# Start-up of the first batch: mixing-weight preparation split over two engines and two half-sized stages, with the first batch's attention stages reordered

A Trainium2 kernel in raw Bass, reviewed for correctness before it was run.

## The reference

~~~python
import numpy as np
import jax
import jax.numpy as jnp
def _softmax(x, axis=-1):
    return jax.nn.softmax(x, axis=axis)
def _gelu(x):
    return jax.nn.gelu(x, approximate=True)
def _silu(x):
    return jax.nn.silu(x)
def _sigmoid(x):
    return jax.nn.sigmoid(x)
def _layernorm(x, axis=-1, eps=1e-05):
    m = jnp.mean(x, axis=axis, keepdims=True)
    v = jnp.var(x, axis=axis, keepdims=True)
    return (x - m) / jnp.sqrt(v + eps)
def _scatter_add(tgt, idx, src, axis=0):
    return tgt.at[idx].add(src)
def _segment_sum(src, seg, n):
    return jax.ops.segment_sum(src, seg, n)
kernel_name = 'mk_vit_tower_d1_tok_img1024_r4_7b8331'
def setup_inputs(seed: int=0):
    np.random.seed(seed)
    _w = jnp.asarray
    def _rec_inputs():
        import jax
        import jax.numpy as jnp
        _rk = jax.random.key(seed)
        x = -0.000125008 + 0.999885 * jax.random.normal(jax.random.fold_in(_rk, 1), (8, 512, 256, 4), jnp.float32)
        return x
    x = _rec_inputs()
    def _L0_tok_setup():
        import jax, jax.numpy as jnp
        import numpy as np
        key = jax.random.key(seed)
        k1, k2, k3 = jax.random.split(key, 3)
        B, H, I, O, Dp1 = (4, 512, 256, 256, 4)
        x = jax.random.normal(k1, (B, H, I, Dp1), dtype=jnp.float32)
        weight = 0.1 * jax.random.normal(k2, (O, Dp1), dtype=jnp.float32)
        weighted_sum = 0.1 * jax.random.normal(k3, (O, I), dtype=jnp.float32)
        return {'x': x, 'weight': weight, 'weighted_sum': weighted_sum}
    _L0_tok_all = _L0_tok_setup()
    _L0_tok_in = {k: v for k, v in _L0_tok_all.items() if k in ('weight', 'weighted_sum')}
    del _L0_tok_all
    def _L0_attn_setup():
        import jax, jax.numpy as jnp
        import numpy as np
        B, S, D = (2, 512, 256)
        H = 16
        HD = D // H
        SCALE = HD ** (-0.5)
        EPS = 1e-12
        def _rope_sin_cos(length, half, dtype):
            positions = jnp.arange(length, dtype=dtype)
            freqs = jnp.arange(half, dtype=dtype)
            inv_freq = 1.0 / 2500 ** (freqs / max(1, half))
            theta = jnp.einsum('s,f->sf', positions, inv_freq)
            return (jnp.sin(theta)[None, None], jnp.cos(theta)[None, None])
        def _rotate(x, sin, cos):
            x_even = x[..., 0::2]
            x_odd = x[..., 1::2]
            r_even = x_even * cos - x_odd * sin
            r_odd = x_even * sin + x_odd * cos
            return jnp.stack([r_even, r_odd], axis=-1).reshape(x.shape)
        key = jax.random.key(seed)
        k1, k2, k3 = jax.random.split(key, 3)
        tokens = jax.random.normal(k1, (B, S, D), dtype=jnp.float32)
        qkv_w = jax.random.normal(k2, (3 * D, D), dtype=jnp.float32) * D ** (-0.5)
        qkv_b = jnp.zeros((3 * D,), dtype=jnp.float32)
        out_w = jax.random.normal(k3, (D, D), dtype=jnp.float32) * D ** (-0.5)
        out_b = jnp.zeros((D,), dtype=jnp.float32)
        return {'tokens': tokens, 'qkv_w': qkv_w, 'qkv_b': qkv_b, 'out_w': out_w, 'out_b': out_b}
    _L0_attn_all = _L0_attn_setup()
    _L0_attn_in = {k: v for k, v in _L0_attn_all.items() if k in ('qkv_w', 'qkv_b', 'out_w', 'out_b')}
    del _L0_attn_all
    def _L0_ffn_setup():
        import jax, jax.numpy as jnp
        import numpy as np
        B, S, D, H, E = (4, 512, 256, 1024, 8)
        THRESHOLD = 0.5
        key = jax.random.key(seed)
        ks = jax.random.split(key, 7)
        s_in = 1.0 / np.sqrt(D)
        s_h = 1.0 / np.sqrt(H)
        return {'x': jax.random.normal(ks[0], (B, S, D), dtype=jnp.float32), 'Wg': jax.random.uniform(ks[1], (D, E), jnp.float32, -s_in, s_in), 'bg': jax.random.uniform(ks[2], (E,), jnp.float32, -s_in, s_in), 'W1': jax.random.uniform(ks[3], (E, D, H), jnp.float32, -s_in, s_in), 'b1': jax.random.uniform(ks[4], (E, H), jnp.float32, -s_in, s_in), 'W2': jax.random.uniform(ks[5], (E, H, D), jnp.float32, -s_h, s_h), 'b2': jax.random.uniform(ks[6], (E, D), jnp.float32, -s_h, s_h)}
    _L0_ffn_all = _L0_ffn_setup()
    _L0_ffn_in = {k: v for k, v in _L0_ffn_all.items() if k in ('Wg', 'bg', 'W1', 'b1', 'W2', 'b2')}
    del _L0_ffn_all
    return {'x': x, 'L0_tok_weight': _L0_tok_in['weight'], 'L0_tok_weighted_sum': _L0_tok_in['weighted_sum'], 'L0_attn_qkv_w': _L0_attn_in['qkv_w'], 'L0_attn_qkv_b': _L0_attn_in['qkv_b'], 'L0_attn_out_w': _L0_attn_in['out_w'], 'L0_attn_out_b': _L0_attn_in['out_b'], 'L0_ffn_Wg': _L0_ffn_in['Wg'], 'L0_ffn_bg': _L0_ffn_in['bg'], 'L0_ffn_W1': _L0_ffn_in['W1'], 'L0_ffn_b1': _L0_ffn_in['b1'], 'L0_ffn_W2': _L0_ffn_in['W2'], 'L0_ffn_b2': _L0_ffn_in['b2']}
def reference(x, L0_tok_weight, L0_tok_weighted_sum, L0_attn_qkv_w, L0_attn_qkv_b, L0_attn_out_w, L0_attn_out_b, L0_ffn_Wg, L0_ffn_bg, L0_ffn_W1, L0_ffn_b1, L0_ffn_W2, L0_ffn_b2):
    import jax
    import jax.numpy as jnp
    def _L0_tok_ref(x, weight, weighted_sum):
        import jax, jax.numpy as jnp
        import numpy as np
        return jnp.einsum('bhid,oi,od->bho', x, weighted_sum, weight)
    def _L0_attn_ref(tokens, qkv_w, qkv_b, out_w, out_b):
        import jax, jax.numpy as jnp
        import numpy as np
        B, S, D = (2, 512, 256)
        H = 16
        HD = D // H
        SCALE = HD ** (-0.5)
        EPS = 1e-12
        def _rope_sin_cos(length, half, dtype):
            positions = jnp.arange(length, dtype=dtype)
            freqs = jnp.arange(half, dtype=dtype)
            inv_freq = 1.0 / 2500 ** (freqs / max(1, half))
            theta = jnp.einsum('s,f->sf', positions, inv_freq)
            return (jnp.sin(theta)[None, None], jnp.cos(theta)[None, None])
        def _rotate(x, sin, cos):
            x_even = x[..., 0::2]
            x_odd = x[..., 1::2]
            r_even = x_even * cos - x_odd * sin
            r_odd = x_even * sin + x_odd * cos
            return jnp.stack([r_even, r_odd], axis=-1).reshape(x.shape)
        batch, length, _ = tokens.shape
        qkv = tokens @ qkv_w.T + qkv_b
        qkv = qkv.reshape(batch, length, 3, H, HD)
        qkv = jnp.transpose(qkv, (0, 3, 1, 2, 4))
        q, k, v = (qkv[..., 0, :], qkv[..., 1, :], qkv[..., 2, :])
        sin, cos = _rope_sin_cos(length, HD // 2, q.dtype)
        q = _rotate(q, sin, cos)
        k = _rotate(k, sin, cos)
        q = q / jnp.maximum(jnp.linalg.norm(q, axis=-1, keepdims=True), EPS)
        k = k / jnp.maximum(jnp.linalg.norm(k, axis=-1, keepdims=True), EPS)
        scores = jnp.einsum('bhqd,bhkd->bhqk', q, k) * SCALE
        attn = jax.nn.softmax(scores, axis=-1)
        out = jnp.einsum('bhqk,bhkd->bhqd', attn, v)
        out = jnp.transpose(out, (0, 2, 1, 3)).reshape(batch, length, D)
        return out @ out_w.T + out_b
    def _L0_ffn_ref(x, Wg, bg, W1, b1, W2, b2):
        import jax, jax.numpy as jnp
        import numpy as np
        B, S, D, H, E = (4, 512, 256, 1024, 8)
        THRESHOLD = 0.5
        b, s, d = x.shape
        x_flat = x.reshape(-1, d)
        probs = jax.nn.sigmoid(x_flat @ Wg + bg)
        mask = (probs > THRESHOLD).astype(x_flat.dtype)
        weights = probs * mask
        h = jax.nn.relu(jnp.einsum('td,edh->eth', x_flat, W1) + b1[:, None, :])
        expert_out = jnp.einsum('eth,ehd->etd', h, W2) + b2[:, None, :]
        combined = jnp.einsum('te,etd->td', weights, expert_out)
        return combined.reshape(b, s, d)
    h = _L0_tok_ref(x, L0_tok_weight, L0_tok_weighted_sum)
    h = h + _L0_attn_ref(_layernorm(h, axis=-1), L0_attn_qkv_w, L0_attn_qkv_b, L0_attn_out_w, L0_attn_out_b)
    h = h + _L0_ffn_ref(_layernorm(h, axis=-1), L0_ffn_Wg, L0_ffn_bg, L0_ffn_W1, L0_ffn_b1, L0_ffn_W2, L0_ffn_b2)
    return h
_drawn_inputs = setup_inputs
def setup_inputs(seed=0):
    import zlib
    import numpy as np
    out = dict(_drawn_inputs(seed))
    spreads = {'L0_attn_qkv_b': (0.0, 0.1), 'L0_attn_out_b': (0.0, 0.1)}
    factors = {}
    for name, (base, spread) in spreads.items():
        noise = np.random.default_rng([zlib.crc32(name.encode()), seed]).standard_normal(out[name].shape)
        drawn = base * np.exp(spread * noise) if base else spread * noise
        out[name] = jnp.asarray(drawn.astype(out[name].dtype))
    for name, factor in factors.items():
        out[name] = (out[name] * factor).astype(out[name].dtype)
    return out
~~~

## The kernel before

This version passed the check below.

Parts that the change does not touch are left out, as marked.

~~~python
from contextlib import ExitStack
import concourse.bass as bass
from concourse import mybir
F32 = mybir.dt.float32
F32R = mybir.dt.float32r
F16 = mybir.dt.float16
I32 = mybir.dt.int32
ALU = mybir.AluOpType
ACT = mybir.ActivationFunctionType
AX = mybir.AxisListType
P = 128
BATCHES = 8
TOKENS = 512
TT = TOKENS // P
D = 256
DK = D // P
TAPS = 4
XK = D * TAPS // P
HEADS = 16
HD = D // HEADS
GROUPS = HEADS // 4
QKV = 3 * D
EXPERTS = 8
HIDDEN = 1024
HM = HIDDEN // P
CHUNKS = EXPERTS * HM
LAG = 3
HBUFS = 4
UNITS = GROUPS * TT
LN_EPS = 1e-5
NORM_EPS = 1e-12
SCORE_SCALE = HD ** -0.5
ONE_BITS = 127 << 23
EXPONENT = 0x7F800000
RSQRT_GUESS = 0x5F3759DF
TOP = 2.0 ** 14
FLOOR = 2.0 ** -40
def attention_order(alone=False):
    steps = []
    for t in range(TT):
        steps += [(MIX[t - 1] - 0.05 if t else 0.3, "split", t), (MIX[t], "mix", t),
                  (9.0 + 1.5 * t, "ln1_turn", t), (10.55 + 1.5 * t, "qkv", t), (10.6 + 1.5 * t, "rotate", t),
                  (17.1 + 1.5 * t, "unit", t), (18.6 + 1.5 * t, "stack", t), (20 + 1.5 * t, "qk_turn", t)]
    steps += [(6.8, "ln1", 0), (13.65, "qk_norm", 0), (15.8, "qk_norm", 1)]
    if alone:
        order = ["ln1_turn 0", "ln1_turn 1", "qkv 0", "rotate 0", "ln1_turn 2", "qkv 1", "rotate 1", "qk_norm 0",
                 "unit 0", "ln1_turn 3", "qkv 2", "stack 0", "rotate 2", "unit 1", "qk_turn 0", "qkv 3", "stack 1",
                 "rotate 3", "qk_turn 1", "qk_norm 1", "unit 2", "stack 2", "unit 3", "qk_turn 2", "stack 3",
                 "qk_turn 3"]
        places = {name: 8 + 0.1 * k for k, name in enumerate(order)}
        steps = [(places.get(f"{stage} {n}", at), stage, n) for at, stage, n in steps]
    first = 25.6
    for n in range(2 * UNITS):
        steps.append((first + PACE * n, "scores", n))
    for u in range(UNITS):
        steps.append((first + PACE * (2 * u + 3) + 0.1, "weigh", u))
    for g in range(GROUPS):
        steps += [(first + PACE * (8 * (g + 1) + 1) + 0.15, "out_copy", g),
                  (first + PACE * (8 * (g + 1) + 3) + 0.2, "out_turn", g)]
    tail = first + PACE * (2 * UNITS + 4) + 1
    for t in range(TT):
        steps += [(tail + t, "att_turn", t), (tail + t + 1.1, "project", t), (tail + 7.6 + 0.8 * t, "ln2_turn", t),
# ... lines 63 to 67 left out
PACE = 0.66
MIX = [2.1, 3.5, 4.9, 6.3]
PIECES = 4
def bodies():
# ... lines 72 to 80 left out
    def merge(waiting, hand, done=0):
        waiting, order = sorted(waiting, key=lambda s: s[0]), []
        for c in range(CHUNKS + LAG):
            if c < CHUNKS:
                if c >= done:
                    order.append(("f1", c))
                if c == HM // 2:
                    order.append(("hand_acc", 0))
                while waiting and waiting[0][0] < c + 0.5:
                    order.append(waiting.pop(0)[1:])
            else:
                while waiting:
                    order.append(waiting.pop(0)[1:])
                if hand and c == CHUNKS:
                    order.append(("hand_x", 0))
            if c >= LAG:
                order.append(("f2", c - LAG))
                if (c - LAG) % HM == HM - 1:
                    order.append(("acc", (c - LAG) // HM))
            while waiting and waiting[0][0] < c + 1:
                order.append(waiting.pop(0)[1:])
        return order
    between = {("split", 2): [("projections", 0)],
               ("scores", 3): [("maxima", 0), ("maxima", 1), ("reduce", 0), ("scales", 0)],
               ("scores", 7): [("parts", 0)], ("scores", 11): [("parts", 1)],
               ("scores", 15): [("parts", 2)], ("scores", 19): [("parts", 3)],
               ("scores", 31): [("maxima", 2), ("maxima", 3), ("reduce", 1), ("scales", 1)],
               ("logits", TT - 1): [("hand_x", 0), ("f1", 0)],
               ("gates", 0): [("f1", 1)]}
    first = []
    for step in attention_order(alone=True):
        first += [step[1:]] + between.get(step[1:], [])
    return first, merge(attention + prep, True, done=2), merge(attention, True), merge([], False)
def exps_first(order):
    order = list(order)
    for k in range(len(order) - 1):
        if order[k][0] == "f1" and order[k + 1][0] == "scores":
            order[k], order[k + 1] = order[k + 1], order[k]
    return order
class Signal:
    def __init__(self, sem, per_batch):
        self.sem, self.per_batch = sem, per_batch
    def at(self, batch, count):
        return batch * self.per_batch + count
def wait(eng, signal, batch, count):
    value = signal.at(batch, count)
    if not (isinstance(value, int) and value <= 0):
        eng.wait_ge(signal.sem, value)
class Chain:
    def __init__(self, sem):
        self.sem, self.per_batch, self.count = sem, None, 0
    def start(self, batch):
        if self.count:
            self.per_batch = self.count
        self.batch, self.count = batch, 0
    def link(self, eng, ins):
        ins.then_inc(self.sem, 1)
        self.count += 1
        base = 0 if self.per_batch is None else self.batch * self.per_batch
        eng.wait_ge(self.sem, base + self.count)
def build(nc, x_t, mix_w, mix_sum_t, qkv_w_t, qkv_b, out_w_t, out_b, gate_w, gate_b, w1, b1_t, w2, b2,
          rope_cos, rope_sin, unit, out):
    first_order, second_order, merged, last_order = bodies()
    w1_parts = nc.dram_tensor("w1_parts", [EXPERTS, P, 2, DK, HIDDEN], F16, kind="Internal").ap()
    w2_parts = nc.dram_tensor("w2_parts", [EXPERTS, P, 2, HM, D], F16, kind="Internal").ap()
    with ExitStack() as ctx:
        def sb(name, shape, dt=F32):
            return ctx.enter_context(nc.sbuf_tensor(name, shape, dt))
        def bank(name):
            return ctx.enter_context(nc.psum_tensor(name, [P, 512], F32))
        def sem(name):
            return ctx.enter_context(nc.semaphore(name))
# ... lines 153 to 219 left out
        pow2 = sb("pow2", [P, 2])
        inv2 = sb("inv2", [P, 2])
        scl = sb("scl", [P, 2])
        bank_s = [bank(f"bank_s{i}") for i in range(2)]
        bank_m = bank("bank_m")
        bank_o = bank("bank_o")
        bank_h = [bank(f"bank_h{i}") for i in range(2)]
        bank_f = [bank(f"bank_f{i}") for i in range(2)]
        turn_ps = bank_m[:, :].rearrange("p (k t) -> p k t", t=P)
        tile_ps = [b[:, 0:DK * P].rearrange("p (k t) -> p k t", t=P) for b in (bank_m, bank_o)]
        consts_in = sem("consts_in")
        pool_consts = sem("pool_consts")
        mix_in = sem("mix_in")
        proj_in = sem("proj_in")
        mix_made = sem("mix_made")
        set_hi = sem("set_hi")
        set_lo = sem("set_lo")
        raw_in = [sem(f"raw_in{i}") for i in range(2)]
        maxima = sem("maxima")
        maxima_all = sem("maxima_all")
        scales = sem("scales")
        scale_v = Chain(sem("scale_v"))
        parts_hi = sem("parts_hi")
        parts_lo = sem("parts_lo")
        parts_out = [sem(f"parts_out{i}") for i in range(2)]
        w1_in = [signal(f"w1_in{i}", 16 * EXPERTS // 2) for i in range(2)]
        w2_in = [signal(f"w2_in{i}", 16 * EXPERTS // 2) for i in range(2)]
# ... lines 247 to 312 left out
        def piece(p, part):
            half, quarter = divmod(p % PIECES, PIECES // 2)
            w = (w2s if half else w1s)[p // PIECES % 2]
            cut = slice(1024 * quarter, 1024 * (quarter + 1))
            return (w[:, part].rearrange("p k n -> p (k n)")[:, cut],
                    raw[:, 2048 * half:2048 * (half + 1)][:, cut], scl[:, half:half + 1])
        def run(eng, steps):
            def ordered(steps_):
                return exps_first(steps_) if eng is nc.scalar else steps_
            for stage, n in first_order:
                steps(stage, n, 0 if stage == "f1" else None, 0)
            for stage, n in ordered(second_order):
                steps(stage, n, 0, 1)
            with eng.Fori(1, BATCHES - 1) as i:
                for stage, n in ordered(merged):
                    steps(stage, n, i, i + 1)
            for stage, n in last_order:
                steps(stage, n, BATCHES - 1, None)
        taps = raw[:, 0:TAPS * D].rearrange("p (t o) -> p t o", t=TAPS)
        sums = raw[:, TAPS * D:(TAPS + DK) * D].rearrange("p (k o) -> p k o", k=DK)
        raw_qkv = raw[:, 2048:2048 + DK * QKV]
        raw_out = raw[:, 2048 + DK * QKV:2048 + DK * (QKV + D)]
        made = probs[0][:].rearrange("p j t -> p (j t)")
        half_x = [slice(XK // 2 * i, XK // 2 * (i + 1)) for i in range(2)]
        half_mix = [slice(XK // 2 * D * i, XK // 2 * D * (i + 1)) for i in range(2)]
        flat_mix = [mix[:, part].rearrange("p k o -> p (k o)") for part in range(2)]
        @block.sync
        def _(sp):
            def load_x(b, tiles):
                for t in tiles:
                    wait(sp, x_lo, b, 2 * (t - 1))
                    wait(sp, x_hi, b, 2 * (t - 1))
                    sp.dma_start(xraw[t % 2][:], x_t[b * TT + t]).then_inc(x_in[t % 2].sem, 16)
            sp.dma_start(sums, mix_sum_t.rearrange("(k p) o -> p k o", p=P)).then_inc(mix_in, 16)
            sp.dma_start(taps, mix_w.partition_broadcast(P)).then_inc(mix_in, 16)
            load_x(0, [0])
            sp.dma_start(raw_qkv.rearrange("p (k n) -> p k n", k=DK),
                         qkv_w_t.rearrange("(k p) n -> p k n", p=P)).then_inc(proj_in, 16)
            sp.dma_start(raw_out.rearrange("p (k n) -> p k n", k=DK),
                         out_w_t.rearrange("(k p) n -> p k n", p=P)).then_inc(proj_in, 16)
            load_x(0, [1])
            for dst, src in ((ident, unit), (qkvb, qkv_b.partition_broadcast(P)), (cos, rope_cos), (sin, rope_sin),
                             (outb, out_b.partition_broadcast(P)), (gatew, gate_w.rearrange("(k p) e -> p k e", p=P)),
                             (gateb, gate_b.partition_broadcast(P)), (b1raw, b1_t), (b2sb, b2)):
                sp.dma_start(dst[:], src).then_inc(consts_in, 16)
            load_x(0, [2, 3])
            def load_raw(e):
                if e:
                    sp.wait_ge(parts_lo, PIECES * (e - 1) + PIECES // 2)
                else:
                    sp.wait_ge(set_lo, 4)
                sp.dma_start(raw[:, 0:2048].rearrange("p (k n) -> p k n", k=DK),
                             w1[e].rearrange("(k p) n -> p k n", p=P)).then_inc(raw_in[0], 16)
                if e:
                    sp.wait_ge(parts_lo, PIECES * e)
                sp.dma_start(raw[:, 2048:4096].rearrange("p (k n) -> p k n", k=HM),
                             w2[e].rearrange("(k p) n -> p k n", p=P)).then_inc(raw_in[1], 16)
            def store_parts(e):
                sp.wait_ge(parts_hi, PIECES * (e + 1))
                sp.wait_ge(parts_lo, PIECES * (e + 1))
                sp.dma_start(w1_parts[e], w1s[e % 2][:]).then_inc(parts_out[e % 2], 16)
                sp.dma_start(w2_parts[e], w2s[e % 2][:]).then_inc(parts_out[e % 2], 16)
            def load_expert(b, e):
                s = e % 2
                wait(sp, z_ready, b, HM * (e - 1))
                sp.dma_start(w1s[s][:], w1_parts[e]).then_inc(w1_in[s].sem, 16)
                wait(sp, f2_done, b, HM * (e - 1))
                sp.dma_start(w2s[s][:], w2_parts[e]).then_inc(w2_in[s].sem, 16)
            def store(b):
                for half in range(2):
                    tiles = slice(TT // 2 * half, TT // 2 * (half + 1))
                    wait(sp, acc_done, b, EXPERTS * TT - TT // 2 * (1 - half))
                    sp.dma_start(out[b].rearrange("(t p) d -> p t d", p=P)[:, tiles], acc[:, tiles])\
                      .then_inc(stored.sem, 16)
# ... lines 387 to 397 left out
            for done in parts_out:
                sp.wait_ge(done, 32 * EXPERTS // 2)
            load_x(2, [0, 1])
            load_expert(1, 0)
# ... lines 402 to 417 left out
            body(BATCHES - 1, False, False)
            sp.wait_ge(stored.sem, 32 * BATCHES)
        @block.gpsimd
        def _(pool):
            def steps(stage, n, fb, ab):
                if stage == "f1":
                    wait(pool, h_hi, fb, 2 * (n + 1))
                    wait(pool, f2_done, fb, n - HBUFS + 1)
                    pool.tensor_tensor(hl[n % HBUFS][:], h32[n % 2][:], hh[n % HBUFS][:], ALU.subtract)\
                        .then_inc(h_lo.sem, 1)
                elif stage == "rotate":
                    wait(pool, qkv_out, ab, 2 * n + 1)
                    wait(pool, summed, ab, n)
                    wait(pool, b2_done, ab, 0)
                    pool.tensor_tensor(tmp_a[:].rearrange("p (h d) -> p h d", d=HD),
                                       qk[:, n, :].rearrange("p (h d) -> p h d", d=HD),
                                       cos[:, n, :].unsqueeze(1).broadcast_to([P, 2 * HEADS, HD]), ALU.mult)\
                        .then_inc(cosined.sem, 1)
                elif stage == "reduce":
                    pool.wait_ge(maxima, 3 * (n + 1))
                    if n:
                        pool.wait_ge(scales, n)
                    pool.partition_all_reduce(mxr[:], mx[:], P, bass.bass_isa.ReduceOp.max).then_inc(maxima_all, 1)
                elif stage == "qkv" and n == TT - 1:
                    wait(pool, ln1_out, ab, TT)
                    pool.tensor_tensor(resid[:], resid[:], outb[:].unsqueeze(1).broadcast_to([P, TT, D]),
                                       ALU.add).then_inc(resid_biased.sem, 1)
            pool.memset(v1[:, :, :, 1, :], 1.0).then_inc(pool_consts, 1)
            pool.wait_ge(consts_in, 16 * 9)
            pool.tensor_copy(ident16[:], ident[:]).then_inc(pool_consts, 1)
            run(pool, steps)
        @block.scalar
        def _(act):
            def copy(out_ap, in_ap):
                return act.activation(out_ap, in_ap, ACT.Copy)
            for i in range(2):
                act.wait_ge(mix_made, i + 1)
                copy(flat_mix[0][:, half_mix[i]], made[:, half_mix[i]]).then_inc(set_hi, 1)
            def take_turned(t, a, b, alone):
                dst, done = ((qt, qt_out), (kt, kt_out))[a]
                wait(act, stack_turned, b, 2 * t + a + 1)
                wait(act, scored, b, 0)
                copy(dst[:, :, t * P:(t + 1) * P], qk_turn_bank(a, alone)).then_inc(done.sem, 1)
            def split_x(b, t):
                wait(act, x_in[t % 2], b, 16 * (t // 2 + 1))
                for half in range(2):
                    wait(act, x_used, b, 2 * (t - 1) + half + 1)
                    copy(xh[:, half_x[half]], xraw[t % 2][:, half_x[half]]).then_inc(x_hi.sem, 1)
            def steps(stage, n, fb, ab):
                if stage == "split":
                    split_x(ab, n)
                elif stage == "projections":
                    act.wait_ge(proj_in, 32)
                    copy(qkvw[:, 0].rearrange("p k n -> p (k n)"), raw_qkv).then_inc(set_hi, 1)
                    copy(outw[:, 0].rearrange("p k n -> p (k n)"), raw_out).then_inc(set_hi, 1)
                elif stage == "ln1_turn":
                    wait(act, ln1_turned, ab, n + 1)
                    if n >= 2:
                        wait(act, qkv_done, ab, n - 1)
                    wait(act, projected, ab, 0)
                    copy(turned_h[:, n % 2], tile_ps[n % 2]).then_inc(ln1_hi.sem, 1)
                elif stage == "rotate":
                    wait(act, qkv_out, ab, 2 * n + 1)
                    wait(act, summed, ab, n)
                    wait(act, weighed, ab, 0)
                    act.activation(squares, qk[:, n, :], ACT.Square).then_inc(squared.sem, 1)
                elif stage == "stack":
                    wait(act, qk_unit, ab, n + 1)
                    for a in range(2):
                        wait(act, stack_turned, ab, 2 * (n - 1) + a + 1)
                        high, _, unit_qk = stack_slots(n, a)
                        copy(high, unit_qk).then_inc(stack_hi.sem, 1)
                        if n:
                            take_turned(n - 1, a, ab, fb is None)
                elif stage == "qk_turn" and n == TT - 1:
                    for a in range(2):
                        take_turned(n, a, ab, fb is None)
                elif stage == "scores":
                    u, half = divmod(n, 2)
# ... lines 497 to 502 left out
                elif stage == "out_copy":
                    wait(act, weighed, ab, 4 * (n + 1))
                    wait(act, o_turned, ab, n)
                    copy(osb[:], bank_o[:, :]).then_inc(o_out.sem, 1)
                elif stage == "att_turn":
                    wait(act, att_turned, ab, n + 1)
                    if n >= 2:
                        wait(act, projected, ab, n - 1)
                    wait(act, qkv_done, ab, TT)
                    copy(turned_h[:, n % 2], tile_ps[n % 2]).then_inc(att_hi.sem, 1)
                elif stage == "ln2_turn":
                    wait(act, ln2_turned, ab, n + 1)
                    if n >= 2:
                        wait(act, gated, ab, n - 1)
                        wait(act, ln2_lo, ab, n - 1)
                    copy(wide[:, n % 2], tile_ps[n % 2]).then_inc(ln2_wide.sem, 1)
                    wait(act, handed_x, ab, 0)
                    copy(x16n[:, 0, :, n * P:(n + 1) * P], tile_ps[n % 2]).then_inc(ln2_wide.sem, 1)
                elif stage == "gates":
                    wait(act, logit, ab, 1)
                    act.activation(eg[:], lg[:], ACT.Exp, scale=-1.0).then_inc(gexp.sem, 1)
                elif stage == "gates_turn":
                    wait(act, gturned, ab, 1)
                    copy(wt, bank_m[0:EXPERTS, :]).then_inc(gt_out.sem, 1)
                elif stage == "f1":
                    e, m = divmod(n, HM)
# ... lines 529 to 535 left out
                elif stage == "parts" and n >= PIECES:
                    e, p = divmod(n, PIECES)
                    act.wait_ge(scales, e + 1)
                    if e >= 2 and p == 0:
                        act.wait_ge(parts_out[e % 2], 32 * (e // 2))
                        wait(act, z_ready, 0, HM * (e - 1))
                    if e >= 2 and p == PIECES // 2:
                        wait(act, f2_done, 0, HM * (e - 1))
                    high, cut, scale = piece(n, 0)
# ... lines 545 to 547 left out
        def _(pe):
            def parts(out_ap, high, low, w, lo_w, start=True, stop=True):
                n = len(high)
                for k in range(n):
                    pe.matmul(out_ap, high[k], w[k], start=start and k == 0, stop=False, skip_group_check=True)
                    pe.matmul(out_ap, high[k], lo_w[k], start=False, stop=False, skip_group_check=True)
                    last = pe.matmul(out_ap, low[k], w[k], start=False, stop=stop and k == n - 1,
                                     skip_group_check=True)
                return last
            def turn(signal_, t, source):
                for k in range(DK):
                    last = pe.transpose(tile_ps[t % 2][:, k, :], source(k), ident[:])
                last.then_inc(signal_.sem, 1)
            def steps(stage, n, fb, ab):
                if stage == "mix":
                    wait(pe, mixed_out, ab, 2 * (n - 1))
                    if n == 0 and fb is None:
                        pe.wait_ge(set_lo, 2)
                    if n < 2:
                        wait(pe, accn_ready, ab, 0)
                    for half in range(2):
                        wait(pe, x_hi, ab, 2 * n + half + 1)
                        wait(pe, x_lo, ab, 2 * n + half + 1)
                        ks = range(XK)[half_x[half]]
                        last = parts(bank_s[n % 2][:, 0:D], [xh[:, k, :] for k in ks], [xl[:, k, :] for k in ks],
                                     [mix[:, 0, k, :] for k in ks], [mix[:, 1, k, :] for k in ks],
                                     start=half == 0, stop=half == 1)
                        last.then_inc(x_used.sem, 1)
                elif stage == "ln1_turn":
                    wait(pe, ln1_out, ab, n + 1)
                    if n >= 2:
                        wait(pe, ln1_lo, ab, n - 1)
                    elif n == 1:
                        wait(pe, ln2_wide, ab, 0)
                    else:
                        wait(pe, gt_out, ab, 0)
                    if n == 0 and fb is None:
                        pe.wait_ge(consts_in, 16 * 9)
                    turn(ln1_turned, n, lambda k: normed[:, n, k * P:(k + 1) * P])
                elif stage == "qkv":
                    wait(pe, ln1_hi, ab, n + 1)
                    wait(pe, ln1_lo, ab, n + 1)
                    wait(pe, mixed_out, ab, 2 * TT)
                    if fb is None and n >= 2:
                        wait(pe, qkv_out, ab, 2 * (n - 1))
                    elif fb is not None:
                        wait(pe, qkv_out, ab, 2 * n)
                    at_qk, at_v = qkv_banks(n, fb is None)
                    if n == 0 and fb is None:
                        pe.wait_ge(set_lo, 4)
                    high = [turned_h[:, n % 2, k, :] for k in range(DK)]
                    low = [turned_l[:, n % 2, k, :] for k in range(DK)]
# ... lines 600 to 618 left out
                elif stage == "scores":
# ... lines 620 to 624 left out
                    for j in range(2):
                        h = 4 * g + 2 * half + j
                        lo = 64 * j
                        wait(pe, exped, ab, 2 * n + j - (3 if fb is None else 1))
                        pe.matmul(score_bank(2 * n + j, fb is None)[:, :], kt[lo:lo + 64, h // 2, tile * P:(tile + 1) * P],
                                  qt[lo:lo + 64, h // 2, :], start=True, stop=True).then_inc(scored.sem, 1)
# ... lines 631 to 696 left out
                elif stage == "f1":
# ... lines 698 to 706 left out
                    for k in range(DK):
                        for wp, xp in ((0, 0), (0, 1), (1, 0)):
                            last = pe.matmul(bank_h[n % 2][:, :], w[:, wp, k, m * P:(m + 1) * P], x16[:, xp, k, :],
                                             start=(k == 0 and wp + xp == 0), stop=(k == DK - 1 and wp == 1),
                                             skip_group_check=True)
                    last.then_inc(z_ready.sem, 1)
                elif stage == "f2":
                    e, m = divmod(n, HM)
                    wait(pe, h_lo, fb, n + 1)
                    if m == 0 and isinstance(fb, int) and fb == 0:
                        pe.wait_ge(parts_lo, PIECES * (e + 1))
                    elif m == 0:
                        wait(pe, w2_in[e % 2], fb - 1, 16 * (e // 2 + 1))
                    w = w2s[e % 2]
                    for t in range(TT):
                        if m == 0 and t % 2 == 0:
                            wait(pe, acc_done, fb, TT * (e - 1) + t + 2)
                        o = bank_f[t // 2][:, t % 2 * D:(t % 2 + 1) * D]
                        high, low = hh[n % HBUFS][:, t * P:(t + 1) * P], hl[n % HBUFS][:, t * P:(t + 1) * P]
                        pe.matmul(o, high, w[:, 0, m, :], start=(m == 0 and t % 2 == 0), stop=False,
                                  skip_group_check=True)
                        pe.matmul(o, high, w[:, 1, m, :], start=False, stop=False, skip_group_check=True)
                        last = pe.matmul(o, low, w[:, 0, m, :], start=False, stop=(m == HM - 1),
                                         skip_group_check=True)
                    last.then_inc(f2_done.sem, 1)
            run(pe, steps)
        @block.vector
        def _(dve):
            dve.wait_ge(mix_in, 32)
            rows = made.rearrange("p (k o) -> p k o", o=D)
            for i in range(2):
                for k in range(XK // 2 * i, XK // 2 * (i + 1)):
                    ins = dve.tensor_tensor(rows[:, k, :], sums[:, k % DK, :], taps[:, k // DK, :], ALU.mult)
                ins.then_inc(mix_made, 1)
            for i in range(2):
                dve.wait_ge(set_hi, i + 1)
                dve.tensor_tensor(flat_mix[1][:, half_mix[i]], made[:, half_mix[i]],
                                  flat_mix[0][:, half_mix[i]].bitcast(F32), ALU.subtract).then_inc(set_lo, 1)
            def rsqrt(v, cut):
                a, b, c = y1[:, cut], y2[:, cut], y3[:, cut]
                att_v.link(dve, dve.tensor_scalar(b.bitcast(I32), v.bitcast(I32), 1, None,
                                                  ALU.logical_shift_right))
                att_v.link(dve, dve.tensor_scalar(a.bitcast(I32), b.bitcast(I32), -1.0, float(RSQRT_GUESS),
                                                  ALU.mult, ALU.add))
                for _ in range(3):
                    att_v.link(dve, dve.scalar_tensor_tensor(b, a, -0.5, a, ALU.mult, ALU.mult))
                    att_v.link(dve, dve.tensor_tensor(c, b, v, ALU.mult))
                    att_v.link(dve, dve.scalar_tensor_tensor(a, c, 1.5, a, ALU.add, ALU.mult))
            def norm_scale(b):
                dve.tensor_tensor(gap[:], stats[:, :, 0, 1], stats[:, :, 1, 1], ALU.subtract)
                dve.tensor_tensor(mean[:], stats[:, :, 0, 1], stats[:, :, 1, 1], ALU.add)
                att_v.link(dve, dve.tensor_tensor(var[:], stats[:, :, 0, 2], stats[:, :, 1, 2], ALU.add))
                dve.tensor_scalar(mean[:], mean[:], 0.5, None, ALU.mult)
                att_v.link(dve, dve.scalar_tensor_tensor(gap[:], gap[:], 0.25, gap[:], ALU.mult, ALU.mult))
                att_v.link(dve, dve.scalar_tensor_tensor(var[:], var[:], 1.0 / D, gap[:], ALU.mult, ALU.add))
                att_v.link(dve, dve.tensor_scalar(var[:], var[:], LN_EPS, None, ALU.add))
                rsqrt(var[:], slice(0, TT))
            def steps(stage, n, fb, ab):
                if stage == "split":
                    if n == 0:
                        att_v.start(ab)
                    wait(dve, x_in[n % 2], ab, 16 * (n // 2 + 1))
                    for half in range(2):
                        wait(dve, x_hi, ab, 2 * n + half + 1)
                        wait(dve, x_used, ab, 2 * (n - 1) + half + 1)
                        dve.tensor_tensor(xl[:, half_x[half]], xraw[n % 2][:, half_x[half]],
                                          xh[:, half_x[half]].bitcast(F32), ALU.subtract).then_inc(x_lo.sem, 1)
                elif stage == "projections":
                    for w, cut in ((qkvw, raw_qkv), (outw, raw_out)):
                        high, low = (w[:, part].rearrange("p k n -> p (k n)") for part in range(2))
                        dve.wait_ge(set_hi, 3 if w is qkvw else 4)
                        dve.tensor_tensor(low, cut, high.bitcast(F32), ALU.subtract).then_inc(set_lo, 1)
                elif stage == "mix":
                    wait(dve, x_used, ab, 2 * (n + 1))
                    dve.tensor_copy(resid[:, n, :], bank_s[n % 2][:, 0:D]).then_inc(mixed_out.sem, 1)
                    dve.bn_stats(stats[:, n].rearrange("p h s -> p (h s)"), bank_s[n % 2][:, 0:D])\
                       .then_inc(mixed_out.sem, 1)
                elif stage == "ln1":
                    wait(dve, mixed_out, ab, 2 * TT)
                    norm_scale(ab)
                    if fb is None:
                        dve.wait_ge(consts_in, 16 * 9)
                    wait(dve, ln2_turned, ab, 0)
                    for t in range(TT):
                        dve.tensor_scalar(normed[:, t, :], resid[:, t, :], mean[:, t:t + 1], y1[:, t:t + 1],
                                          ALU.subtract, ALU.mult).then_inc(ln1_out.sem, 1)
                elif stage == "ln1_turn":
                    wait(dve, ln1_hi, ab, n + 1)
                    if n >= 2:
                        wait(dve, qkv_done, ab, n - 1)
                    dve.tensor_tensor(turned_l[:, n % 2], tile_ps[n % 2], turned_h[:, n % 2].bitcast(F32),
                                      ALU.subtract)\
                       .then_inc(ln1_lo.sem, 1)
                elif stage == "qkv":
# ... lines 801 to 836 left out
                elif stage == "stack":
                    wait(dve, qk_unit, ab, n + 1)
                    for a in range(2):
                        high, low, unit_qk = stack_slots(n, a)
                        wait(dve, stack_hi, ab, 2 * n + a + 1)
                        wait(dve, stack_turned, ab, 2 * (n - 1) + a + 1)
                        dve.tensor_tensor(low, unit_qk, high, ALU.subtract).then_inc(stack_ready.sem, 1)
                elif stage == "out_turn":
                    wait(dve, o_turned, ab, n + 1)
# ... lines 846 to 849 left out
                    dve.tensor_tensor(att[:, :, n * 4 * HD:(n + 1) * 4 * HD].rearrange("p t (j d) -> p t j d", d=HD),
                                      rows[:, :, :, 0:HD], rc[:].unsqueeze(3).broadcast_to([P, TT, 4, HD]),
                                      ALU.mult).then_inc(att_out.sem, 1)
                elif stage == "att_turn":
                    wait(dve, att_hi, ab, n + 1)
# ... lines 855 to 859 left out
                elif stage == "project":
# ... lines 861 to 863 left out
                    ins = dve.tensor_tensor(accn[:, n, :], bank_s[n % 2][:, 0:D], resid[:, n, :], ALU.add)
                    ins.then_inc(h2_out.sem, 1)
                    wait(dve, h2_out, ab, n + 1)
                    att_v.link(dve, dve.bn_stats(stats[:, n].rearrange("p h s -> p (h s)"), accn[:, n, :]))
                elif stage == "ln2":
                    norm_scale(ab)
                    wait(dve, ln1_turned, ab, TT)
                    for t in range(TT):
                        dve.tensor_scalar(normed[:, t, :], accn[:, t, :], mean[:, t:t + 1], y1[:, t:t + 1],
                                          ALU.subtract, ALU.mult).then_inc(ln2_out.sem, 1)
                elif stage == "ln2_turn":
                    wait(dve, ln2_wide, ab, 2 * (n + 1))
# ... lines 876 to 892 left out
                elif stage == "bias2":
                    wait(dve, b2_done, ab, 2)
                    for s in range(2):
                        cut = accn[:, 2 * s:2 * s + 2, :].rearrange("p t d -> p (t d)")
                        ins = dve.tensor_tensor(cut, bank_s[s][:, :], cut, ALU.add)
                    ins.then_inc(accn_ready.sem, 1)
                elif stage == "hand_x":
                    if fb is not None:
# ... lines 901 to 932 left out
                elif stage == "parts":
                    high, _, _ = piece(n, 0)
                    low, cut, scale = piece(n, 1)
                    if n < PIECES:
                        dve.tensor_scalar(high, cut, scale, None, ALU.mult).then_inc(parts_hi, 1)
                    dve.wait_ge(parts_hi, n + 1)
                    dve.scalar_tensor_tensor(low, cut, scale, high, ALU.mult, ALU.subtract).then_inc(parts_lo, 1)
            def make_scales(e):
                link = scale_v.link
# ... lines 942 to 952 left out
                link(dve, dve.scalar_tensor_tensor(unscale[:, e:e + 1], pow2[:, 0:1], TOP ** -2, pow2[:, 1:2],
                                                   ALU.mult, ALU.mult))
                dve.tensor_scalar(b1s[:, e, :], b1raw[:, e, :], scl[:, 0:1], None, ALU.mult).then_inc(scales, 1)
            run(dve, steps)
_OUTS = [((8, 512, 256), "float32")]
# ... lines 958 to 966 left out
def kernel(**inputs):
# ... lines 968 to 994 left out
    for name, a in laid.items():
        a = _np.ascontiguousarray(a)
        arrays[f"in_{name}_dram"] = a
        args.append(nc.dram_tensor(f"in_{name}_dram", a.shape, _mybir.dt.from_np(a.dtype), kind="ExternalInput").ap())
    for n, (shape, dtype) in enumerate(_OUTS):
        dt = _mybir.dt.from_np(_np.dtype(dtype))
        args.append(nc.dram_tensor(f"out_{n}_dram", shape, dt, kind="ExternalOutput").ap())
# ... lines 1002 to 1006 left out
~~~

## The change

The change shortens the kernel's start. The combined mixing weights are built in two halves, one on VectorE and one on GpSimd, each gated by the part of the tap load it needs. Their high/low split becomes a `mix_weights` stage interleaved with the first x tiles, so the first matmuls can begin on half the weights. The projection split moves one tile earlier, and the stand-alone order of the first batch runs the last layernorm turn and `qkv` 2 ahead of `qk_norm` 0.

~~~diff
--- before.py
+++ after.py
@@ -42,11 +42,11 @@
                   (9.0 + 1.5 * t, "ln1_turn", t), (10.55 + 1.5 * t, "qkv", t), (10.6 + 1.5 * t, "rotate", t),
                   (17.1 + 1.5 * t, "unit", t), (18.6 + 1.5 * t, "stack", t), (20 + 1.5 * t, "qk_turn", t)]
     steps += [(6.8, "ln1", 0), (13.65, "qk_norm", 0), (15.8, "qk_norm", 1)]
     if alone:
-        order = ["ln1_turn 0", "ln1_turn 1", "qkv 0", "rotate 0", "ln1_turn 2", "qkv 1", "rotate 1", "qk_norm 0",
-                 "unit 0", "ln1_turn 3", "qkv 2", "stack 0", "rotate 2", "unit 1", "qk_turn 0", "qkv 3", "stack 1",
-                 "rotate 3", "qk_turn 1", "qk_norm 1", "unit 2", "stack 2", "unit 3", "qk_turn 2", "stack 3",
+        order = ["ln1_turn 0", "ln1_turn 1", "qkv 0", "rotate 0", "ln1_turn 2", "qkv 1", "rotate 1",
+                 "ln1_turn 3", "qkv 2", "rotate 2", "qk_norm 0", "unit 0", "qkv 3", "stack 0", "rotate 3", "unit 1",
+                 "qk_turn 0", "stack 1", "qk_norm 1", "qk_turn 1", "unit 2", "stack 2", "unit 3", "qk_turn 2", "stack 3",
                  "qk_turn 3"]
         places = {name: 8 + 0.1 * k for k, name in enumerate(order)}
         steps = [(places.get(f"{stage} {n}", at), stage, n) for at, stage, n in steps]
     first = 25.6
@@ -99,16 +99,16 @@
                     order.append(("acc", (c - LAG) // HM))
             while waiting and waiting[0][0] < c + 1:
                 order.append(waiting.pop(0)[1:])
         return order
-    between = {("split", 2): [("projections", 0)],
+    between = {("split", 0): [("mix_weights", 1)], ("split", 1): [("projections", 0)],
                ("scores", 3): [("maxima", 0), ("maxima", 1), ("reduce", 0), ("scales", 0)],
                ("scores", 7): [("parts", 0)], ("scores", 11): [("parts", 1)],
                ("scores", 15): [("parts", 2)], ("scores", 19): [("parts", 3)],
                ("scores", 31): [("maxima", 2), ("maxima", 3), ("reduce", 1), ("scales", 1)],
                ("logits", TT - 1): [("hand_x", 0), ("f1", 0)],
                ("gates", 0): [("f1", 1)]}
-    first = []
+    first = [("mix_weights", 0)]
     for step in attention_order(alone=True):
         first += [step[1:]] + between.get(step[1:], [])
     return first, merge(attention + prep, True, done=2), merge(attention, True), merge([], False)
 def exps_first(order):
@@ -228,11 +228,11 @@
         turn_ps = bank_m[:, :].rearrange("p (k t) -> p k t", t=P)
         tile_ps = [b[:, 0:DK * P].rearrange("p (k t) -> p k t", t=P) for b in (bank_m, bank_o)]
         consts_in = sem("consts_in")
         pool_consts = sem("pool_consts")
-        mix_in = sem("mix_in")
+        mix_in = [sem(f"mix_in{i}") for i in range(2)]
         proj_in = sem("proj_in")
-        mix_made = sem("mix_made")
+        mix_made = [sem(f"mix_made{i}") for i in range(2)]
         set_hi = sem("set_hi")
         set_lo = sem("set_lo")
         raw_in = [sem(f"raw_in{i}") for i in range(2)]
         maxima = sem("maxima")
@@ -335,17 +335,27 @@
         made = probs[0][:].rearrange("p j t -> p (j t)")
         half_x = [slice(XK // 2 * i, XK // 2 * (i + 1)) for i in range(2)]
         half_mix = [slice(XK // 2 * D * i, XK // 2 * D * (i + 1)) for i in range(2)]
         flat_mix = [mix[:, part].rearrange("p k o -> p (k o)") for part in range(2)]
+        def make_mix(eng, half):
+            rows = made.rearrange("p (k o) -> p k o", o=D)
+            eng.wait_ge(mix_in[0], 32)
+            if half:
+                eng.wait_ge(mix_in[1], 16)
+            for k in range(XK)[half_x[half]]:
+                ins = eng.tensor_tensor(rows[:, k, :], sums[:, k % DK, :], taps[:, k // DK, :], ALU.mult)
+            ins.then_inc(mix_made[half], 1)
         @block.sync
         def _(sp):
             def load_x(b, tiles):
                 for t in tiles:
                     wait(sp, x_lo, b, 2 * (t - 1))
                     wait(sp, x_hi, b, 2 * (t - 1))
                     sp.dma_start(xraw[t % 2][:], x_t[b * TT + t]).then_inc(x_in[t % 2].sem, 16)
-            sp.dma_start(sums, mix_sum_t.rearrange("(k p) o -> p k o", p=P)).then_inc(mix_in, 16)
-            sp.dma_start(taps, mix_w.partition_broadcast(P)).then_inc(mix_in, 16)
+            sp.dma_start(sums, mix_sum_t.rearrange("(k p) o -> p k o", p=P)).then_inc(mix_in[0], 16)
+            sp.dma_start(taps[:, 0:TAPS // 2], mix_w[0:TAPS // 2].partition_broadcast(P)).then_inc(mix_in[0], 16)
+            sp.dma_start(taps[:, TAPS // 2:TAPS], mix_w[TAPS // 2:TAPS].partition_broadcast(P))\
+              .then_inc(mix_in[1], 16)
             load_x(0, [0])
             sp.dma_start(raw_qkv.rearrange("p (k n) -> p k n", k=DK),
                          qkv_w_t.rearrange("(k p) n -> p k n", p=P)).then_inc(proj_in, 16)
             sp.dma_start(raw_out.rearrange("p (k n) -> p k n", k=DK),
@@ -441,19 +451,17 @@
                 elif stage == "qkv" and n == TT - 1:
                     wait(pool, ln1_out, ab, TT)
                     pool.tensor_tensor(resid[:], resid[:], outb[:].unsqueeze(1).broadcast_to([P, TT, D]),
                                        ALU.add).then_inc(resid_biased.sem, 1)
+            make_mix(pool, 1)
             pool.memset(v1[:, :, :, 1, :], 1.0).then_inc(pool_consts, 1)
             pool.wait_ge(consts_in, 16 * 9)
             pool.tensor_copy(ident16[:], ident[:]).then_inc(pool_consts, 1)
             run(pool, steps)
         @block.scalar
         def _(act):
             def copy(out_ap, in_ap):
                 return act.activation(out_ap, in_ap, ACT.Copy)
-            for i in range(2):
-                act.wait_ge(mix_made, i + 1)
-                copy(flat_mix[0][:, half_mix[i]], made[:, half_mix[i]]).then_inc(set_hi, 1)
             def take_turned(t, a, b, alone):
                 dst, done = ((qt, qt_out), (kt, kt_out))[a]
                 wait(act, stack_turned, b, 2 * t + a + 1)
                 wait(act, scored, b, 0)
@@ -465,8 +473,11 @@
                     copy(xh[:, half_x[half]], xraw[t % 2][:, half_x[half]]).then_inc(x_hi.sem, 1)
             def steps(stage, n, fb, ab):
                 if stage == "split":
                     split_x(ab, n)
+                elif stage == "mix_weights":
+                    act.wait_ge(mix_made[n], 1)
+                    copy(flat_mix[0][:, half_mix[n]], made[:, half_mix[n]]).then_inc(set_hi, 1)
                 elif stage == "projections":
                     act.wait_ge(proj_in, 32)
                     copy(qkvw[:, 0].rearrange("p k n -> p (k n)"), raw_qkv).then_inc(set_hi, 1)
                     copy(outw[:, 0].rearrange("p k n -> p (k n)"), raw_out).then_inc(set_hi, 1)
@@ -560,13 +571,13 @@
                 last.then_inc(signal_.sem, 1)
             def steps(stage, n, fb, ab):
                 if stage == "mix":
                     wait(pe, mixed_out, ab, 2 * (n - 1))
-                    if n == 0 and fb is None:
-                        pe.wait_ge(set_lo, 2)
                     if n < 2:
                         wait(pe, accn_ready, ab, 0)
                     for half in range(2):
+                        if n == 0 and fb is None:
+                            pe.wait_ge(set_lo, half + 1)
                         wait(pe, x_hi, ab, 2 * n + half + 1)
                         wait(pe, x_lo, ab, 2 * n + half + 1)
                         ks = range(XK)[half_x[half]]
                         last = parts(bank_s[n % 2][:, 0:D], [xh[:, k, :] for k in ks], [xl[:, k, :] for k in ks],
@@ -731,18 +742,8 @@
                     last.then_inc(f2_done.sem, 1)
             run(pe, steps)
         @block.vector
         def _(dve):
-            dve.wait_ge(mix_in, 32)
-            rows = made.rearrange("p (k o) -> p k o", o=D)
-            for i in range(2):
-                for k in range(XK // 2 * i, XK // 2 * (i + 1)):
-                    ins = dve.tensor_tensor(rows[:, k, :], sums[:, k % DK, :], taps[:, k // DK, :], ALU.mult)
-                ins.then_inc(mix_made, 1)
-            for i in range(2):
-                dve.wait_ge(set_hi, i + 1)
-                dve.tensor_tensor(flat_mix[1][:, half_mix[i]], made[:, half_mix[i]],
-                                  flat_mix[0][:, half_mix[i]].bitcast(F32), ALU.subtract).then_inc(set_lo, 1)
             def rsqrt(v, cut):
                 a, b, c = y1[:, cut], y2[:, cut], y3[:, cut]
                 att_v.link(dve, dve.tensor_scalar(b.bitcast(I32), v.bitcast(I32), 1, None,
                                                   ALU.logical_shift_right))
@@ -770,8 +771,15 @@
                         wait(dve, x_hi, ab, 2 * n + half + 1)
                         wait(dve, x_used, ab, 2 * (n - 1) + half + 1)
                         dve.tensor_tensor(xl[:, half_x[half]], xraw[n % 2][:, half_x[half]],
                                           xh[:, half_x[half]].bitcast(F32), ALU.subtract).then_inc(x_lo.sem, 1)
+                elif stage == "mix_weights":
+                    if n == 0:
+                        make_mix(dve, 0)
+                    dve.wait_ge(set_hi, n + 1)
+                    dve.wait_ge(mix_made[n], 1)
+                    dve.tensor_tensor(flat_mix[1][:, half_mix[n]], made[:, half_mix[n]],
+                                      flat_mix[0][:, half_mix[n]].bitcast(F32), ALU.subtract).then_inc(set_lo, 1)
                 elif stage == "projections":
                     for w, cut in ((qkvw, raw_qkv), (outw, raw_out)):
                         high, low = (w[:, part].rearrange("p k n -> p (k n)") for part in range(2))
                         dve.wait_ge(set_hi, 3 if w is qkvw else 4)
~~~

## The check

The check is the build for the chip, then a run in the instruction-level simulator with its race detector on. The run must end, and the outputs must be finite and agree with the reference within bounds. The ways it can end:

A. it passes
B. a data race: two accesses to the same memory (SBUF, PSUM or DRAM) that nothing orders, a PSUM bank conflict among them
C. a semaphore race: a wait that different increments can meet, or an increment or clear that is not ordered with a wait and can change what the wait sees
D. deadlock or hang: instructions wait on each other for ever, whether the build finds the cycle, the simulator stops, or the run times out
E. NaN or inf turns up in an output or on the way
F. wrong values: finite, but they differ from the reference by more than the check allows
G. a read of memory that was never written or still holds another tile's data, or an access out of bounds
H. the build refuses the kernel: no space, an operand or instruction that the hardware rules do not allow, or a check of the builder such as low-precision accumulation
I. the chip stops the program with an error

## The review, before the run

**Order of the start.** With `MIX = [2.1, 3.5, 4.9, 6.3]`, and assuming `attention_order` sorts its steps, the first list begins: mix_weights 0, split 0, mix_weights 1, split 1, projections, mix 0, split 2, mix 1. PE and GpSimd show no branch for `mix_weights` and skip it.

**Tap and sum loads.** `mix_in[0]` receives 16 for `sums` and 16 for taps 0:2. `mix_in[1]` receives 16 for taps 2:4.
- XK is 8. Half 0 covers k = 0..3, so `k // DK` is 0 or 1. Half 1 covers k = 4..7, so it is 2 or 3.
- VectorE waits for 32 on the first semaphore. GpSimd waits for that and for 16 on the second.
- Every wait is for the full total, so a partial DMA completion cannot meet it.

**`made` (in `probs[0]`).** VectorE writes columns 0:1024 and GpSimd 1024:2048, so the writes are disjoint.
- Each engine has its own `mix_made[half]`, which avoids one count fed by two engines.
- ScalarE waits `act.wait_ge(mix_made[n], 1)`. VectorE waits on both `set_hi` and `mix_made[n]` before the subtraction.
- Only the last of four products increments. In-order completion on an engine covers the other three, and none of them reads another's output. The old VectorE code relied on the same thing.
- Later writers of `probs` follow PE work that waited for `set_lo` 2.

**`raw` reuse.** `load_raw(0)` overwrites `sums` and `taps` after `sp.wait_ge(set_lo, 4)`. GpSimd now reads them too. VectorE waits for `mix_made[1]` before the increment that makes `set_lo` 2, so those reads are ordered before the load.

**Counts.** ScalarE gives `set_hi` 1, 2 in the two weight stages and 3, 4 in projections. VectorE's `set_lo` follows the same order. PE now waits `pe.wait_ge(set_lo, half + 1)` per half, and QKV still waits for 4.

**Deadlock at the start.** ScalarE's split 1 waits for `x_used` 1 and 2, which come from PE's mix 0.
- Mix 0 needs `set_lo` 2 and `x_lo` 2.
- VectorE reaches both before its own split 1. `set_hi` 2 precedes ScalarE's split 1.
- `proj_in` DMAs are issued without waits, so the earlier projections cannot stall SP. x tile 2 needs only `x_lo` and `x_hi` at 2.

**Reordered list.** All 26 names occur once.
- qk_turn n-1 precedes stack n, so the `stack_turned` waits can be met. Stack n precedes qk_turn n, so turned copies are taken before the bank is reused.
- Stack 0, 1 and 2 come before unit 1, 2 and 3.
- rotate 2 before qk_norm 0 is already the merged order (13.6 against 13.65). rotate 3 still precedes qk_norm 1.
- `att_v` sees the same number of links, and its waits follow program order on VectorE.

**PSUM.** qkv 3 now precedes qk_turn 0 on PE and waits for `qkv_out` 4, which frees its double buffer. If qk_turn shared banks with QKV or `tile_ps`, its `stack_ready` from stack 0 follows VectorE's ln1_turn 3 and qkv 3, so those reads are finished.

**Scratch.** `tmp_a` and `squares` stay guarded by `summed`. GpSimd's rotate 3 starts after qkv 3, which follows unit 0. rotate 2 no longer overlaps stack 0, and rotate 3 overlapping it is the kind of overlap the old order already had.

**Numerics and build.** GpSimd multiplies the same operands, apparently fp32 SBUF data with no PSUM access. `mix_w[0:TAPS // 2]` needs `mix_w` to be [4, 256], which the old broadcast into `[P, 4, D]` implies. Two more semaphores is a small addition.

**Least trusted place.** VectorE's split 0 now writes `xl` before the second half of `made` is read. That would corrupt weights only if `xl` aliased `probs[0]`. The allocation is not shown. `squares`, by contrast, carries an explicit `weighed` wait, while `xl` has none. Other hidden buffers in unit and stack are a smaller doubt.

Chances: A 88%, B 4%, C 1%, D 2%, E 0.5%, F 2%, G 0.5%, H 1.5%, I 0.5%.

Forecast: A.

## The result

The version passed the check.

## Why

**Two engines now fill `made`.**
- VectorE computes k = 0..3 and GpSimd k = 4..7, which are columns 0:1024 and 1024:2048. The writes do not overlap.
- Each half has its own semaphore, and ScalarE waits with `act.wait_ge(mix_made[n], 1)`. With the old single `mix_made`, a GpSimd increment arriving first could have met the wait for half 0, leaving ScalarE to copy unfinished products (not run).
- VectorE's subtraction waits for `set_hi` n + 1, and ScalarE gives that only after its own wait on `mix_made[n]`. The extra `dve.wait_ge(mix_made[n], 1)` states the dependency directly.

**The load is cut in two.**
- `mix_in[0]` receives `sums` and the first two taps, and is awaited only at its total of 32.
- `mix_in[1]` receives the other two taps and is awaited at 16.
- The Trainium skill's page "DMA: Bandwidth & Descriptors" warns that two DMAs in flight on one semaphore can meet an intermediate value together. No wait on `mix_in` uses an intermediate value. One semaphore for all three loads with a wait at 32 would have been such a slip (not run).

**The place of the second weight stage.** This is the likeliest place for a deadlock.
- ScalarE's order is `mix_weights` 0, `split` 0, `mix_weights` 1, `split` 1, `projections`, if the step list is sorted.
- The second half of `split` 1 waits for `x_used` 2, from PE's `mix` 0. PE first needs `set_lo` 2, from VectorE's `mix_weights` 1. VectorE needs `set_hi` 2, from ScalarE's `mix_weights` 1. That stage stands before `split` 1, so the chain ends.
- Attached to `("split", 1)` in `between`, it would stand after `split` 1. ScalarE would then wait for an `x_used` that depends on its own later copy, and the start would hang (not run).

**PE's finer wait.** `pe.wait_ge(set_lo, half + 1)` matches the weight halves. The slices of `half_x` give k = 0..3 and then 4..7, and `half_mix` covers the same k at 256 columns each. VectorE raises `set_lo` to 1 and 2 in the weight stages and to 3 and 4 in `projections`.

**Reuse of `raw`.** `sp.wait_ge(set_lo, 4)` still guards the first expert load. GpSimd's new reads of `sums` and `taps` come before `mix_made[1]`, which VectorE awaits before it raises `set_lo` to 2.

**The reordered attention stages.**
- All 26 names appear once. GpSimd's order over its visible branches is unchanged. On PE, whose `qk_turn` branch is left out, `qkv` 3 moves ahead of `qk_turn` 0 in the list. On VectorE `qkv` 3 moves ahead of `stack` 0; what else may change there lies in lines left out.
- `qkv` 3 waits for `qkv_out` 4, raised for tiles 0 and 1, and those stages stand earlier.
- ScalarE exchanges `rotate` 2 with `stack` 0 and `rotate` 3 with `stack` 1.
- Each `qk_turn` n-1 stands before `stack` n, where ScalarE takes the turned tile, and each `stack` n before `qk_turn` n. Moving `stack` 1 ahead of `qk_turn` 0 would make ScalarE wait for `stack_turned` from a stage that lies further on. Whether that closes a cycle depends on lines left out.

**Not settled.** The run shows that no access was found unordered. It does not show which waits were needed, nor that the start became faster. The full bodies of `qkv`, `unit` and `qk_norm`, and the allocations of `probs` and `xl`, are left out.

## On a chip

One new hardware dependence visible here is GpSimd's single increment on the last of four products. The Trainium skill's "GPSIMD Engine Reference" says an instruction completes only when all eight cores have finished, and each core works on its own 16 partitions, which supports the scheme. Nothing shown runs this version on a chip or times it.

## The review in hindsight

The forecast was right. The deciding step was the start-up deadlock check: "`set_hi` 2 precedes ScalarE's split 1", together with the observation that `mix_made[half]` "avoids one count fed by two engines". Those close the two places where the change could most easily have broken.

The reordering was argued less tightly. "rotate 3 overlapping it is the kind of overlap the old order already had" reasons by likeness; a semaphore, `summed`, is named just before it, but for `tmp_a` and `squares` alone. Comparing the old and new lists engine by engine would have been stronger: GpSimd's visible order does not change, PE moves one stage, ScalarE exchanges two pairs, and VectorE, whose branches are partly left out, is where the rest has to be compared.

The doubt about `xl` lying over `probs[0]` could not be closed from the lines shown. The race detector reported no conflict, which counts against that overlap.

## What to carry to other kernels

When work that one engine did alone is split over two, and nothing orders their increments, give each producer its own semaphore, or wait only for the combined total. The same holds for DMAs that share a semaphore and that nothing orders: wait only for the full sum of all of them that may be in flight on it. When a preparation step moves into a staged order, follow the chain from each wait behind it and confirm that it never leads to a later step of the same engine.
